# A change to a kernel

A Trainium2 kernel in raw Bass. Each change is traced through the code before it is run; then its result is given, and at the end why.

## The inputs

From the reference program:

~~~python
kernel_name = 'mk_cond_seq_d2_seqx_r2_ed7e4c'
~~~

The reference program's inputs, by name, type and shape:

~~~text
x: float32 [128, 128, 1024]
itok_B_1_2: int32 [128]
L0_cond_W_down: float32 [3, 1024, 512]
L0_cond_b_down: float32 [3, 512]
L0_cond_W_up: float32 [3, 512, 1024]
L0_cond_b_up: float32 [3, 1024]
L0_cond_gamma: float32 [3, 1024]
L0_cond_beta: float32 [3, 1024]
L1_cond_W_down: float32 [3, 1024, 512]
L1_cond_b_down: float32 [3, 512]
L1_cond_W_up: float32 [3, 512, 1024]
L1_cond_b_up: float32 [3, 1024]
L1_cond_ln_w: float32 [3, 1024]
L1_cond_ln_b: float32 [3, 1024]
~~~

## The kernel

This version passes the check below. Parts that the changes do not touch are left out, as marked.

~~~python
import concourse.bass as bass
import numpy as np
from concourse import mybir
from contextlib import ExitStack
NB = 128
H = 1024
K = 512
NP = NB // 2 + 1
NSLOT = 2 * NP
NPH = 2 * NP
XB = 6
M = 6
EPS = 1e-5
class Pair:
    def __init__(self, c, j=None):
        self.c, self.j = c, j
    def __add__(self, d):
        return Pair(self.c + d, self.j)
    def exists(self):
        return self.j is not None or 0 <= self.c < NPH
    def first(self):
        return self.j is None and self.c == 0
    def last(self):
        return self.j is None and self.c == NPH - 1
    def layer(self):
        return int(self.c >= NP)
    def times(self, per, plus=0):
        n = per * self.c + plus
        return n if self.j is None else self.j * (per * M) + n
    def slot(self, e):
        return 2 * (self.c % (XB // 2)) + e
    def lap(self, n):
        k = self.c // n + 1
        return k if self.j is None else self.j * (M // n) + k
def routed_adapters(nc, x, xB, itok, Wd, bd, Wu, bu, ga, be, out):
    fp32 = mybir.dt.float32
    fp32r = mybir.dt.float32r
    i32 = mybir.dt.int32
    ALU = mybir.AluOpType
    ACT = mybir.ActivationFunctionType
    ctx = ExitStack()
    with ctx:
        def sb(name, shape, dt=fp32):
            return ctx.enter_context(nc.sbuf_tensor(name, shape, dt))
        def pb(name, shape):
            return ctx.enter_context(nc.psum_tensor(name, shape, fp32))
        def sem(name):
            return ctx.enter_context(nc.semaphore(name))
# ... lines 49 to 56 left out
        cbu = sb("cbu", [128, H])
# ... lines 58 to 80 left out
        c_first = sb("c_first", [1, 1], i32)
        c_q = sb("c_q", [1, NPH + 2], i32)
        c_new = sb("c_new", [1, NPH + 1], i32)
        c_near = sb("c_near", [1, NPH + 2], i32)
        c_far = sb("c_far", [1, NPH + 2], i32)
        rf, tf, kf, rq = (xt[:, 0, (NB + 1) * n:(NB + 1) * (n + 1)] for n in range(4))
        less, z0, z1 = (xt[:, 1, NB * n:NB * (n + 1)] for n in range(3))
        m0, m1, oneh = (xt[:, 2, NSLOT * n:NSLOT * (n + 1)] for n in range(3))
        pD = [pb("pD0", [128, K]), pb("pD1", [128, K])]
        bX = [pb("bX0", [128, K]), pb("bX1", [128, K])]
        bZ = pb("bZ", [128, K])
# ... lines 92 to 96 left out
        io = xt[:, 5, 0:NSLOT + 1].bitcast(i32)
        htok = nc.dram_tensor("htok", [2, 128, K], fp32).ap()
        mid = nc.dram_tensor("mid", [NSLOT, 128, H], fp32).ap()
        s_it, s_io, s_id, s_p, s_first, s_oh, s_pc, s_ctl, s_far = (sem(n) for n in (
            "s_it", "s_io", "s_id", "s_p", "s_first", "s_oh", "s_pc", "s_ctl", "s_far"))
        s_rd0 = [sem(f"s_rd0{k}") for k in range(4)]
        s_rd = sem("s_rd")
        s_ru = sem("s_ru")
        f_rd = sem("f_rd")
        f_ru = sem("f_ru")
        s_bd = sem("s_bd")
        s_bu = sem("s_bu")
        s_gb = sem("s_gb")
        s_bz = sem("s_bz")
        s_cb = sem("s_cb")
        s_cg = sem("s_cg")
        s_seen = sem("s_seen")
# ... lines 114 to 118 left out
        s_wd = [sem(f"s_wd{k}") for k in range(2)]
        s_wuh = sem("s_wuh")
        s_wul = sem("s_wul")
        s_wu = [sem(f"s_wu{k}") for k in range(2)]
        s_sub = sem("s_sub")
        s_xq = [sem(f"s_xq{k}") for k in range(2)]
        s_x = [sem(f"s_x{k}") for k in range(XB)]
# ... lines 126 to 152 left out
        def count(eng, s, p, per, plus):
            if p.exists():
                eng.wait_ge(s, p.times(per, plus))
        def steps(eng, body, low, high, ahead, behind):
            for first in (behind, NP + 5):
                for c in range(low, first):
                    body(Pair(c))
                turns = (first // NP * NP + NP - ahead - first) // M
                with eng.Fori(0, turns) as j:
                    for m in range(M):
                        body(Pair(first + m, j))
                low = first + M * turns
            for c in range(low, high):
                body(Pair(c))
        def halves(begin, end):
            def body(i):
                end(i + -1)
                begin(i)
            return body
        def plain_steps(eng, body, low, high):
            for c in range(low, M):
                body(Pair(c))
# ... lines 175 to 180 left out
        def blocks_landed(eng, p, e):
            if p.layer() == 0:
                eng.wait_ge(s_xq[e], p.times(16, 16))
            else:
                eng.wait_ge(s_xq[e], p.times(64, 64 - 48 * NP))
        def turned(eng, p, e):
            eng.wait_ge(s_T, p.times(2, e + 1 - 2 * NP))
        def when(eng, flags, p, do):
            if p.exists() and not p.first():
                with eng.If(eng.value_load(flags[0:1, bass.ds(p.times(1), 1)], min_val=0, max_val=1) == 1):
                    do(p)
        def when_new(eng, p, do):
            if p.first():
                do(p)
            else:
                when(eng, c_new, p, do)
        class Phases:
            def __init__(self, eng, name, begun=0):
                self.eng = eng
                self.reg = eng.alloc_register(name)
                eng.reg_mov(self.reg, begun)
            def next(self):
                before = self.eng.snap(self.reg)
                self.eng.reg_add(self.reg, self.reg, 1)
                return before
        def fetch_down(eng, row, c):
            eng.wait_ge(f_rd, c + 1)
            eng.dma_start(rwd[:, :, :].rearrange("p k n -> p (k n)"), Wd[row, :, :].rearrange("a p n -> (a p) n"))\
               .then_inc(s_rd, 16)
        def fetch_up(eng, row, c):
            eng.wait_ge(f_ru, c + 1)
            eng.dma_start(rwu[:, :, :, :, :].rearrange("p g c n k -> p (g c n k)"),
                          Wu[row, :, :].rearrange("a p n -> (a p) n")).then_inc(s_ru, 16)
# ... lines 214 to 217 left out
        def _(eng):
# ... lines 219 to 221 left out
            def adapter(p):
                return bass.ds(eng.value_load(c_q[0:1, bass.ds(p.times(1), 1)], min_val=0, max_val=5), 1)
# ... lines 224 to 230 left out
            def up_biases(p):
                row = adapter(p)
                count(eng, s_sz, p + -1, 1, 1)
                eng.dma_start(cbu[:, :], bu[row, :].broadcast_to([128, H])).then_inc(s_bu, 16)
# ... lines 235 to 239 left out
            def load_blocks(p, e):
                if not p.exists():
                    return
                if p.layer() == 0:
                    o = item(p, e)
                    count(eng, s_xl, p + -1, 2, e + 1)
                    eng.dma_start(xq[:, e, :, :].rearrange("p b n -> p (b n)"),
                                  xB[bass.ds(o, 1), :, :].rearrange("a p n -> (a p) n")).then_inc(s_xq[e], 16)
                else:
                    o = p.times(2, e - 2 * NP)
                    if (p + -1).layer() == 0:
                        count(eng, s_xl, p + -1, 2, e + 1)
                    else:
                        turned(eng, p + -1, e)
                    for a in range(4):
                        eng.dma_start(xq[32 * a:32 * a + 32, e, :, :],
                                      mid[bass.ds(o, 1), :, 256 * a:256 * a + 256]
                                      .rearrange("a (b j) n -> (a j) b n", j=32)).then_inc(s_xq[e], 16)
            def load_rows(p, e):
                if p.exists():
                    k = p.slot(e)
                    o = item(p, e) if p.layer() == 0 else p.times(2, e - 2 * NP)
                    if (p + -3).exists():
                        eng.wait_ge(s_st[k], (p + -3).lap(3) * 16)
                    eng.dma_start(xt[:, k, :], (x if p.layer() == 0 else mid)[bass.ds(o, 1), :, :]
                                  .rearrange("a p n -> (a p) n")).then_inc(s_x[k], 16)
# ... lines 266 to 277 left out
            def store(p, e):
                if p.last():
                    store_last(p, e)
                elif p.exists():
                    k = p.slot(e)
                    o = p.times(2, e) if p.layer() == 0 else item(p, e)
                    if p.layer() == 1 and e == 1:
                        eng.wait_ge(s_st[p.slot(0)], p.lap(3) * 16)
                        eng.sem_inc(s_alone, 1)
                    count(eng, s_o, p, 2, e + 1)
                    eng.dma_start((mid if p.layer() == 0 else out)[bass.ds(o, 1), :, :].rearrange("a p n -> (a p) n"),
                                  xt[:, k, :]).then_inc(s_st[k], 16)
            def store_h(p, e):
                if p.exists():
                    if (p + -1).exists():
                        eng.wait_ge(s_hq[e], (p + -1).times(64, 64))
                        eng.sem_inc(s_alone, 1)
                    count(eng, s_hg, p, 2, e + 1)
                    eng.dma_start(htok[e, :, :], hg[:, e, :]).then_inc(s_hs[e], 16)
            def load_h(p, e):
                if p.exists():
                    count(eng, s_H, p + -1, 2, e + 1)
                    eng.sem_inc(s_alone, 1)
                    eng.wait_ge(s_hs[e], p.times(16, 16))
                    for a in range(4):
                        eng.dma_start(hq[32 * a:32 * a + 32, e, :, :],
                                      htok[e, :, 128 * a:128 * a + 128].rearrange("(b j) n -> j b n", j=32))\
                           .then_inc(s_hq[e], 16)
            eng.wait_ge(s_first, 1)
            row = bass.ds(eng.value_load(c_first[0:1, 0:1], min_val=0, max_val=2), 1)
            eng.dma_start(cbd[:, :], bd[row, :].broadcast_to([128, K])).then_inc(s_bd, 16)
            eng.wait_ge(f_rd, 1)
            for q in range(4):
                eng.dma_start(rwd[:, 2 * q:2 * q + 2, :].rearrange("p k n -> p (k n)"),
                              Wd[row, :, 2 * K * q:2 * K * q + 2 * K].rearrange("a p n -> (a p) n")).then_inc(s_rd0[q], 16)
            eng.wait_ge(s_ctl, 1)
            def step(i):
                u, v, w, z = i + -3, i + -1, i + -2, i + -4
                load_h(v, 0)
                store_h(v, 1)
                load_blocks(i + 1, 1)
                load_h(v, 1)
                if not (i + 1).first():
                    when_new(eng, i + 1, down_bias)
                load_rows(w, 0)
                load_rows(w, 1)
                store(z, 0)
                store_h(i, 0)
                load_blocks(i + 2, 0)
                store(z, 1)
                when_new(eng, u, gains)
                if i.first():
                    up_biases(i)
                if not v.first():
                    when_new(eng, v, up_biases)
            steps(eng, step, -1, NPH + 4, 2, 6)
            for k in range(4):
                p = Pair(NPH - 3 + k // 2)
                eng.wait_ge(s_st[p.slot(k % 2)], p.lap(3) * 16)
# ... lines 337 to 339 left out
        def _(eng):
            eng.iota(io[:, 0:NSLOT], pattern=[[1, NSLOT]], base=0, channel_multiplier=0).then_inc(s_io, 1)
            eng.iota(io[:, NSLOT:NSLOT + 1], pattern=[[1, 1]], base=0, channel_multiplier=1).then_inc(s_io, 1)
            eng.memset(mhalf[:, :], -0.5).then_inc(s_id, 1)
            eng.memset(rooth[:, :], float(H) ** 0.5).then_inc(s_id, 1)
            eng.memset(zero[:, :], 0.0).then_inc(s_zero, 1)
            eng.wait_ge(s_id, 2)
            eng.wait_ge(s_ctl, 1)
            pg = Phases(eng, "pl_gb")
            def take_gb(p):
                eng.wait_ge(s_gb, pg.next() * 32 + 32)
                eng.sem_inc(s_seen, 1)
            def norm(p):
# ... lines 353 to 360 left out
            def norm_last(p, e):
                n = 2 * (p.c % 2) + e
                count(eng, s_var, p, 1, e + 1)
                eng.tensor_tensor(rstd[:, n:n + 1], var[:, n:n + 1], mhalf[:, 0:1], ALU.pow).then_inc(s_rs, 1)
                count(eng, s_rs, p, 2, 2 * e + 1)
                eng.tensor_tensor(rstd[:, n:n + 1], rstd[:, n:n + 1], rooth[:, 0:1], ALU.mult).then_inc(s_rs, 1)
            def shift(p, e):
                if p.exists():
                    k = p.slot(e)
                    count(eng, s_z, p, 2, e + 1)
                    eng.tensor_tensor(xt[:, k, :], xt[:, k, :], cgb[:, 1, :], ALU.add).then_inc(s_o, 1)
            def sums(p):
                if p.exists():
                    a1, a2 = hT[:, 0, 0:256], hT[:, 0, 256:512]
                    b1, b2 = hT[:, 1, 0:256], hT[:, 1, 256:512]
                    count(eng, s_hl, p + -1, 4, 3)
                    count(eng, s_H, p, 2, 2)
                    eng.tensor_tensor(cs[:, 0, :], b1, b2, ALU.add).then_inc(s_S, 1)
                    count(eng, s_S, p, 4, 1)
                    eng.tensor_tensor(cs[:, 1, :], cs[:, 0, :], a1, ALU.subtract).then_inc(s_S, 1)
                    eng.tensor_tensor(cs[:, 2, :], a1, b1, ALU.subtract).then_inc(s_S, 1)
                    count(eng, s_S, p, 4, 2)
                    eng.tensor_tensor(cs[:, 3, :], a2, cs[:, 1, :], ALU.subtract).then_inc(s_S, 1)
            def step(i):
                w, z = i + -2, i + -4
                sums(w)
                if z.exists():
                    when_new(eng, z, take_gb)
                    eng.sem_inc(s_cg, 1)
                if z.last():
                    norm_last(z, 0)
                    norm_last(z, 1)
                else:
                    norm(z)
                    shift(z, 0)
                    shift(z, 1)
            plain_steps(eng, step, 0, NPH + 4)
        @block.tensor
        def _(eng):
            eng.wait_ge(s_zero, 1)
            for bank in pD:
                last = eng.matmul(bank[:, :], zero[:, 0:128], zero[:, 0:K], start=True, stop=True)
            last.then_inc(s_bits, 1)
            eng.wait_ge(s_oh, 2)
            eng.matmul(pC[0:1, 0:NSLOT], jf[:, :], oneh[:, :], start=True, stop=True)
            eng.matmul(pC[0:1, NSLOT:2 * NSLOT], rf[:, NB:NB + 1], oneh[:, :], start=False, stop=True,
                       skip_group_check=True).then_inc(s_pc, 1)
            for bank in bX + [bZ]:
                last = eng.matmul(bank[:, :], zero[:, 0:128], zero[:, 0:K], start=True, stop=True)
            last.then_inc(s_bits, 1)
            def down(i, e, q):
                if i.exists():
# ... lines 413 to 421 left out
                    if e == 1:
                        last.then_inc(s_Db, 1)
                    elif q == 3:
                        last.then_inc(s_Da, 1)
            def product(u, n, left, bank, start=False):
                if u.exists():
                    count(eng, s_wu[n // 4], u, 1, 1)
                    for c in range(2):
                        for m, (a, w) in enumerate(((hh, wuh), (hh, wul), (hl, wuh))):
                            last = eng.matmul(bank[:, :], a[:, left, 128 * c:128 * c + 128], w[:, n, c, :],
                                              start=(start and c == 0 and m == 0), stop=(c == 1 and m == 2),
                                              skip_group_check=True)
                    last.then_inc(s_P, 1)
            def step(i):
                u = i + -3
                X = bX[u.c % 2]
                count(eng, s_hl, u, 4, 1)
                count(eng, s_sx, u, 1, 1)
                product(u, 0, 0, X)
                down(i, 0, 0)
                count(eng, s_hl, u, 4, 2)
                count(eng, s_sz, u, 1, 1)
                product(u, 1, 1, bZ)
                down(i, 0, 1)
                count(eng, s_v, u, 7, 1)
                product(u, 2, 2, X)
                down(i, 0, 2)
                count(eng, s_hl, u, 4, 3)
                count(eng, s_v, u, 7, 2)
                product(u, 3, 4, bZ)
                down(i, 0, 3)
                count(eng, s_v, u, 7, 3)
                product(u, 4, 3, X)
                down(i, 1, 0)
                count(eng, s_hl, u, 4, 4)
                count(eng, s_v, u, 7, 4)
                product(u, 5, 5, bZ, True)
                down(i, 1, 1)
                count(eng, s_v, u, 7, 5)
                product(u, 6, 6, X)
                down(i, 1, 2)
                down(i, 1, 3)
            plain_steps(eng, step, 0, NPH + 3)
        @block.scalar
        def _(eng):
            eng.wait_ge(s_id, 2)
            eng.activation(gelu_set[:, :], mhalf[:, :], ACT.Gelu)
            eng.wait_ge(s_ctl, 1)
            eng.wait_ge(s_far, 1)
            fd = Phases(eng, "ac_fd", 1)
            fu = Phases(eng, "ac_fu", 1)
            pd = [Phases(eng, f"ac_pd{g}") for g in range(2)]
            pg = [Phases(eng, f"ac_pu{g}") for g in range(2)]
            def adapter(p):
                return bass.ds(eng.value_load(c_q[0:1, bass.ds(p.times(1), 1)], min_val=0, max_val=5), 1)
            def load_down(p):
                fetch_down(eng, adapter(p), fd.next())
            def load_up(p):
                fetch_up(eng, adapter(p), fu.next())
            def high_wd(p, c, q):
                count(eng, s_Db, p + -1, 4, q + 1)
                if p.first():
                    eng.wait_ge(s_rd0[q], 16)
                else:
                    eng.wait_ge(s_rd, c * 16)
                eng.activation(wdh[:, 2 * q:2 * q + 2, :], rwd[:, 2 * q:2 * q + 2, :], ACT.Copy).then_inc(s_wdh, 1)
            def take_wd_0(p):
                c = pd[0].next()
                high_wd(p, c, 0)
                high_wd(p, c, 1)
                eng.wait_ge(s_bd, c * 16 + 16)
                eng.sem_inc(s_seen, 1)
            def take_wd_1(p):
                c = pd[1].next()
                high_wd(p, c, 2)
                high_wd(p, c, 3)
            def high_wu(n, block):
                eng.activation(wuh[:, n, :, :], block, ACT.Copy).then_inc(s_wuh, 1)
            def take_wu_0(p):
                c = pg[0].next()
                count(eng, s_P, p + -1, 7, 4)
                eng.wait_ge(s_ru, c * 16 + 16)
                high_wu(0, b11)
                eng.wait_ge(s_sub, c * 4 + 1)
                high_wu(1, b12)
                eng.wait_ge(s_sub, c * 4 + 2)
                high_wu(2, t2)
                high_wu(3, b22)
            def take_wu_2(p):
                c = pg[1].next()
                eng.wait_ge(s_sub, c * 4 + 4)
                count(eng, s_P, p + -1, 7, 7)
                high_wu(4, b11)
                high_wu(5, b21)
                high_wu(6, t4)
            def high_x(p, e):
                if p.exists():
                    if p.layer() == 0:
                        blocks_landed(eng, p, e)
                        src = xq[:, e, :, :].rearrange("p b n -> p (b n)")
                    else:
                        turned(eng, p, e)
                        src = xT[:, :]
                    if e == 0:
                        count(eng, s_Da, p + -1, 1, 1)
                    else:
                        count(eng, s_Db, p + -1, 4, 4)
                    eng.activation(xh[:, e, :], src, ACT.Copy).then_inc(s_xh, 1)
            def gelu(p, e):
                if p.exists():
                    if e == 0:
                        count(eng, s_Da, p, 1, 1)
                    else:
                        count(eng, s_Db, p, 4, 4)
                    if (p + -1).exists():
                        eng.wait_ge(s_hs[e], (p + -1).times(16, 16))
                    eng.activation(hg[:, e, :], pD[e][:, :], ACT.Gelu).then_inc(s_hg, 1)
            def seed_d(p, e):
                if p.exists():
                    if p.first():
                        eng.wait_ge(s_bits, 1)
                    count(eng, s_hg, p + -1, 2, e + 1)
                    eng.activation(pD[e][:, :], cbd[:, :], ACT.Copy).then_inc(s_sd, 1)
            def seed_x(p):
                if p.exists():
                    if p.first():
                        eng.wait_ge(s_bits, 2)
                    count(eng, s_cb, p, 1, 1)
                    count(eng, s_v, p + -2, 7, 7)
                    eng.activation(bX[p.c % 2][:, :], cbu[:, 0:K], ACT.Copy).then_inc(s_sx, 1)
            def seed_z(p):
                if p.exists():
                    if p.first():
                        eng.wait_ge(s_bits, 2)
                    count(eng, s_cb, p, 1, 1)
                    count(eng, s_v, p + -1, 7, 6)
                    eng.activation(bZ[:, :], cbu[:, K:H], ACT.Copy).then_inc(s_sz, 1)
            def high_h(w, g):
                u = w + -1
                if w.exists():
                    count(eng, s_P, u, 7, 2 * g + 1)
                    if g == 0:
                        count(eng, s_H, w, 2, 1)
                        dst, src = hh[:, 0, :], hT[:, 0, 0:256]
                    elif g == 3:
                        count(eng, s_H, w, 2, 2)
                        dst, src = hh[:, 5:7, :], hT[:, :, 256:512]
                    else:
                        count(eng, s_S, w, 4, 2 * g)
                        dst, src = hh[:, 2 * g - 1:2 * g + 1, :], cs[:, 2 * g - 2:2 * g, :]
                    eng.activation(dst, src, ACT.Copy).then_inc(s_hh, 1)
            def square(u, e, m):
                if u.exists():
                    b = u.c % 2
                    n = 2 * b + e
                    k = 2 * e + m
                    if m == 0:
                        count(eng, s_nm, u, 2, e + 1)
                    count(eng, s_sq, u, 4, k)
                    eng.activation(junk[:, :], xt[:, u.slot(e), K * m:K * m + K], ACT.Square, bias=nmean[:, n:n + 1],
                                   accum_out=ssq[:, b, m, e:e + 1]).then_inc(s_sq, 1)
            def normal(p, e):
                if p.exists() and not p.last():
                    n, k = 2 * (p.c % 2) + e, p.slot(e)
                    count(eng, s_rs, p, 2, 2)
                    count(eng, s_n, p, 2, e + 1)
                    eng.activation(xt[:, k, :], xt[:, k, :], ACT.Copy, scale=rstd[:, n:n + 1]).then_inc(s_z, 1)
            def begin(i):
                when_new(eng, i, take_wd_1)
                high_x(i, 1)
                gelu(i + -1, 1)
                seed_d(i, 1)
                high_h(i + -2, 0)
                if i.first():
                    fetch_up(eng, adapter(i), 0)
                when_new(eng, i + -3, take_wu_2)
                if i.j is None and i.c == 2:
                    take_wu_0(Pair(0))
                when(eng, c_near, i + -2, load_up)
                when(eng, c_far, i, load_up)
                when(eng, c_near, i + 1, load_down)
                when(eng, c_far, i + 2, load_down)
            def end(i):
                u, w = i + -3, i + -2
                high_h(w, 1)
                normal(u + -1, 0)
                high_x(i + 1, 0)
                gelu(i, 0)
                high_h(w, 2)
                when(eng, c_new, w, take_wu_0)
                when_new(eng, i + 1, take_wd_0)
                seed_d(i + 1, 0)
                normal(u + -1, 1)
                seed_x(w)
                seed_z(w)
                square(u, 0, 0)
                square(u, 0, 1)
                high_h(w, 3)
                square(u, 1, 0)
                square(u, 1, 1)
            steps(eng, halves(begin, end), -1, NPH + 5, 0, 5)
        @block.vector
        def _(eng):
            chain = [0]
            def link(ins):
                chain[0] += 1
                ins.then_inc(s_p, 1)
                eng.wait_ge(s_p, chain[0])
            n0, n1, par0, par1, own, pos, edge = (ct[:, n:n + 1] for n in range(7))
            eng.sem_inc(f_rd, 1)
            eng.sem_inc(f_ru, 1)
            eng.wait_ge(s_it, 32)
            eng.wait_ge(s_io, 2)
            eng.tensor_copy(jf[:, :], io[:, NSLOT:NSLOT + 1]).then_inc(s_oh, 1)
            link(eng.tensor_scalar(tf[:, :], it[:, :], 0.0, 3.0, ALU.is_lt, ALU.mult))
            link(eng.tensor_tensor(tf[:, :], tf[:, :], it[:, :], ALU.add))
            link(eng.tensor_scalar(rf[:, :], tf[:, :], 0.0, 2.0, ALU.max, ALU.min))
            eng.tensor_copy(c_first[:, :], rf[0:1, 0:1]).then_inc(s_first, 1)
            link(eng.tensor_scalar(rq[:, :], rf[:, :], rf[:, 0:1], None, ALU.subtract))
            link(eng.tensor_scalar(tf[:, :], rq[:, :], 0.0, 3.0, ALU.is_lt, ALU.mult))
# ... lines 642 to 657 left out
            link(eng.tensor_copy(ct[:, 2:4], ci[:, :]))
            eng.tensor_scalar(m0[:, :], io[:, 0:NSLOT], n0, par0, ALU.is_ge, ALU.mult).then_inc(s_p, 1)
            chain[0] += 1
            link(eng.tensor_scalar(edge, n1, n0, par0, ALU.add, ALU.add))
            eng.tensor_tensor(m0[:, :], io[:, 0:NSLOT], m0[:, :], ALU.subtract).then_inc(s_p, 1)
            chain[0] += 1
            link(eng.tensor_scalar(m1[:, :], io[:, 0:NSLOT], edge, par1, ALU.is_ge, ALU.mult))
            link(eng.tensor_tensor(m0[:, :], m0[:, :], m1[:, :], ALU.subtract))
            eng.tensor_scalar(oneh[:, :], m0[:, :], float(NB - 1), pos, ALU.min, ALU.is_equal).then_inc(s_oh, 1)
            eng.wait_ge(s_pc, 1)
            heads = pC[0:1, NSLOT:2 * NSLOT].rearrange("p (n two) -> p n two", two=2)[:, :, 0]
            eng.tensor_copy(c_ord[:, :], pC[0:1, 0:NSLOT])
# ... lines 670 to 672 left out
            link(eng.tensor_scalar(c_q[:, NP:NPH], heads, 3.0, None, ALU.add))
            eng.tensor_tensor(c_new[:, 1:NPH], c_q[:, 1:NPH], c_q[:, 0:NPH - 1], ALU.not_equal).then_inc(s_ctl, 1)
            eng.wait_ge(s_ctl, 1)
            eng.memset(c_near[:, 0:1], 0)
            eng.memset(c_near[:, NPH:NPH + 2], 0)
            eng.memset(c_far[:, NPH:NPH + 2], 0)
            eng.tensor_tensor(c_near[:, 1:2], c_new[:, 1:2], c_new[:, 0:1], ALU.min)
            link(eng.tensor_tensor(c_near[:, 2:NPH], c_new[:, 1:NPH - 1], c_new[:, 0:NPH - 2], ALU.max))
            link(eng.tensor_tensor(c_near[:, 2:NPH], c_near[:, 2:NPH], c_new[:, 2:NPH], ALU.min))
            eng.tensor_tensor(c_far[:, 0:NPH], c_new[:, 0:NPH], c_near[:, 0:NPH], ALU.subtract).then_inc(s_far, 1)
            eng.wait_ge(s_far, 1)
            pd = [Phases(eng, f"ve_pd{g}") for g in range(2)]
            pt = Phases(eng, "ve_pt")
            pg = [Phases(eng, f"ve_pu{g}") for g in range(2)]
            def low_wd(c, q):
                eng.wait_ge(s_wdh, c * 4 + (q + 1))
                s = slice(2 * q, 2 * q + 2)
                eng.tensor_tensor(wdl[:, s, :], rwd[:, s, :], wdh[:, s, :].bitcast(fp32), ALU.subtract)\
                   .then_inc(s_wdl, 1)
            def take_wd_0(p):
                c = pd[0].next()
                low_wd(c, 0)
                low_wd(c, 1)
                eng.wait_ge(s_wdl, c * 4 + 2)
                eng.sem_inc(s_seen, 1)
            def take_wd_1(p):
                c = pd[1].next()
                low_wd(c, 2)
                low_wd(c, 3)
                eng.wait_ge(s_wdl, c * 4 + 4)
                eng.sem_inc(f_rd, 1)
            def low_wu(c, n, block):
                eng.wait_ge(s_wuh, c + (n + 1))
                eng.tensor_tensor(wul[:, n, :, :], block, wuh[:, n, :, :].bitcast(fp32), ALU.subtract)\
                   .then_inc(s_wul, 1)
            def factors(p):
                c = pt.next()
                eng.wait_ge(s_ru, c * 16 + 16)
                eng.tensor_tensor(b12, b12, b11, ALU.subtract).then_inc(s_sub, 1)
                eng.wait_ge(s_sub, c * 4 + 1)
                eng.tensor_tensor(t2, b22, b12, ALU.subtract).then_inc(s_sub, 1)
                eng.wait_ge(s_sub, c * 4 + 2)
                eng.tensor_tensor(t4, b21, t2, ALU.subtract).then_inc(s_sub, 1)
            def take_wu_0(p):
                c = pg[0].next()
                eng.wait_ge(s_bu, c * 16 + 16)
                eng.tensor_tensor(cbu[:, K:H], cbu[:, K:H], cbu[:, 0:K], ALU.subtract).then_inc(s_bz, 1)
                low_wu(c * 7, 0, b11)
                low_wu(c * 7, 1, b12)
                low_wu(c * 7, 2, t2)
                low_wu(c * 7, 3, b22)
                eng.wait_ge(s_wul, c * 7 + 1)
                eng.tensor_tensor(b11, t2, b11, ALU.subtract).then_inc(s_sub, 1)
                eng.wait_ge(s_wul, c * 7 + 4)
                eng.sem_inc(s_seen, 1)
                eng.wait_ge(s_bz, c + 1)
                eng.sem_inc(s_seen, 1)
            def take_wu_2(p):
                c = pg[1].next()
                low_wu(c * 7, 4, b11)
                low_wu(c * 7, 5, b21)
                low_wu(c * 7, 6, t4)
                eng.wait_ge(s_wul, c * 7 + 7)
                eng.sem_inc(f_ru, 1)
            def ready(p, s):
                if p.exists():
                    eng.sem_inc(s, 1)
            def transpose_x(p, e):
                if p.exists() and p.layer() == 1:
                    blocks_landed(eng, p, e)
                    if e == 0:
                        count(eng, s_xl, p + -1, 2, 2)
                    else:
                        count(eng, s_xl, p, 2, 1)
                    eng.transpose(xT[:, :].rearrange("p (k b j) -> p k b j", b=4, j=32),
                                  xq[:, e, :, :].rearrange("p b (k i) -> p k b i", i=32)).then_inc(s_T, 1)
            def low_x(p, e):
                if p.exists():
                    src = xT[:, :] if p.layer() == 1 else xq[:, e, :, :].rearrange("p b n -> p (b n)")
                    count(eng, s_xh, p, 2, e + 1)
                    eng.tensor_tensor(xl[:, e, :], src, xh[:, e, :].bitcast(fp32), ALU.subtract).then_inc(s_xl, 1)
            def transpose_h(p, e):
                if p.exists():
                    eng.wait_ge(s_hq[e], p.times(64, 64))
                    count(eng, s_S, p + -1, 4, 4)
                    count(eng, s_hl, p + -1, 4, 4)
                    eng.transpose(hT[:, e, :].rearrange("p (k b j) -> p k b j", b=4, j=32),
                                  hq[:, e, :, :].rearrange("p b (k i) -> p k b i", i=32)).then_inc(s_H, 1)
            def low_h(w, g):
                if w.exists():
                    if g == 0:
                        blocks, src = hl[:, 0, :], hT[:, 0, 0:256]
                        high = hh[:, 0, :]
                    elif g == 3:
                        blocks, src, high = hl[:, 5:7, :], hT[:, :, 256:512], hh[:, 5:7, :]
                    else:
                        n = 2 * g - 1
                        blocks, high = hl[:, n:n + 2, :], hh[:, n:n + 2, :]
                        src = cs[:, n - 1:n + 1, :]
                    count(eng, s_hh, w, 4, g + 1)
                    eng.tensor_tensor(blocks, src, high.bitcast(fp32), ALU.subtract).then_inc(s_hl, 1)
            def half(u, e, n):
                return xt[:, u.slot(e), K * n:K * n + K]
            def onto(u, n, bank, e, m):
                if u.exists():
                    if n < 3:
                        eng.wait_ge(s_x[u.slot(e)], u.lap(3) * 16)
                    count(eng, s_P, u, 7, n)
                    eng.tensor_tensor(half(u, e, m), bank[:, :], half(u, e, m), ALU.add).then_inc(s_v, 1)
            def last_onto(u, n, bank, e, m, after):
                if u.exists():
                    b = u.c % 2
                    if after is not None:
                        count(eng, s_v, u, 7, after)
                    count(eng, s_P, u, 7, n)
                    eng.scalar_tensor_tensor(out=half(u, e, m), in0=bank[:, :], scalar=1.0, in1=half(u, e, m),
                                             op0=ALU.mult, op1=ALU.add,
                                             accum_out=ys[:, b, 2 * e + m:2 * e + m + 1]).then_inc(s_v, 1)
            def mean(u, e, n):
                if u.exists():
                    b = u.c % 2
                    count(eng, s_v, u, 7, n)
                    eng.tensor_scalar(nmean[:, 2 * b + e:2 * b + e + 1], ys[:, b, 2 * e:2 * e + 1],
                                      ys[:, b, 2 * e + 1:2 * e + 2], -1.0 / H, ALU.add, ALU.mult).then_inc(s_nm, 1)
            def variance(u):
                if u.exists():
                    b = u.c % 2
                    count(eng, s_sq, u, 4, 4)
                    eng.scalar_tensor_tensor(out=var[:, 2 * b:2 * b + 2], in0=ssq[:, b, 0, :], scalar=H * EPS,
                                             in1=ssq[:, b, 1, :], op0=ALU.add, op1=ALU.add).then_inc(s_var, 1)
            def scale(u, e):
                if u.exists():
                    n, k = 2 * (u.c % 2) + e, u.slot(e)
                    count(eng, s_sq, u, 4, 2 * e + 2)
                    count(eng, s_cg, u, 1, 1)
                    eng.scalar_tensor_tensor(out=xt[:, k, :], in0=xt[:, k, :], scalar=nmean[:, n:n + 1],
                                             in1=cgb[:, 0, :], op0=ALU.add, op1=ALU.mult).then_inc(s_n, 1)
# ... lines 810 to 814 left out
            def finish(u, e):
                n, k = 2 * (u.c % 2) + e, u.slot(e)
                count(eng, s_n, u, 2, e + 1)
                count(eng, s_rs, u, 2, 2 * e + 2)
                for m in range(2):
                    h = slice(K * m, K * m + K)
                    eng.scalar_tensor_tensor(out=xt[:, k, h], in0=xt[:, k, h], scalar=rstd[:, n:n + 1],
                                             in1=cgb[:, 1, h], op0=ALU.mult, op1=ALU.add).then_inc(s_f, 1)
            def last_rows(u):
                variance_last(u, 0)
                scale(u, 0)
                variance_last(u, 1)
                finish(u, 0)
                scale(u, 1)
                finish(u, 1)
            def begin(i):
                u, w = i + -3, i + -2
                transpose_h(w, 0)
                transpose_h(w, 1)
                when_new(eng, i, take_wd_1)
                ready(i, s_wd[1])
                onto(u, 1, bX[u.c % 2], 0, 0)
                low_x(i, 1)
                onto(u, 2, bZ, 1, 1)
                low_h(w, 0)
                if i.j is None and i.c == 2:
                    take_wu_0(Pair(0))
            def end(i):
                u, w = i + -3, i + -2
                X = bX[u.c % 2]
                if (u + -1).last():
                    last_rows(u + -1)
                    return
                if u.last():
                    variance(u + -1)
                onto(u, 3, X, 0, 1)
                when_new(eng, u, take_wu_2)
                ready(u, s_wu[1])
                when(eng, c_near, w, factors)
                if not u.last():
                    variance(u + -1)
                scale(u + -1, 0)
                scale(u + -1, 1)
                low_h(w, 1)
                last_onto(u, 4, bZ, 0, 1, 3)
                transpose_x(i + 1, 0)
                last_onto(u, 5, X, 1, 1, 2)
                low_x(i + 1, 0)
                last_onto(u, 6, bZ, 0, 0, 1)
                mean(u, 0, 6)
                when(eng, c_new, w, take_wu_0)
                ready(w, s_cb)
                ready(w, s_wu[0])
                transpose_x(i + 1, 1)
                when(eng, c_far, i + -1, factors)
                when_new(eng, i + 1, take_wd_0)
                ready(i + 1, s_wd[0])
                low_h(w, 2)
                last_onto(u, 7, X, 1, 0, None)
                mean(u, 1, 7)
                low_h(w, 3)
                if i.j is None and i.c == 1:
                    factors(Pair(0))
            steps(eng, halves(begin, end), -1, NPH + 5, 0, 5)
_OUT = ((NB, 128, H), "float32")
def kernel(x, itok_B_1_2, L0_cond_W_down, L0_cond_b_down, L0_cond_W_up, L0_cond_b_up, L0_cond_gamma, L0_cond_beta,
           L1_cond_W_down, L1_cond_b_down, L1_cond_W_up, L1_cond_b_up, L1_cond_ln_w, L1_cond_ln_b):
# ... lines 882 to 898 left out
    for name, a in given.items():
        a = np.ascontiguousarray(a)
        arrays[f"in_{name}"] = a
        args.append(nc.dram_tensor(f"in_{name}", a.shape, mybir.dt.from_np(a.dtype), kind="ExternalInput").ap())
    out = nc.dram_tensor("out_0", _OUT[0], mybir.dt.from_np(np.dtype(_OUT[1])), kind="ExternalOutput").ap()
# ... lines 904 to 907 left out
~~~

## The check

Each version is built for the chip and then run in the instruction-level simulator with its race detector on. The run must end, and the outputs must be finite and agree with the reference within bounds. A version can fail by a data race, a semaphore race, a deadlock, NaN or inf, wrong values, a read of memory that it has not written, or a refusal by the build. The simulator fills memory that was never written with NaN and refuses most reads of bytes that still belong to an earlier tile.

## Change 1, to the kernel above

~~~diff
--- before.py
+++ after.py
@@ -81,8 +81,8 @@
         c_first = sb("c_first", [1, 1], i32)
         c_q = sb("c_q", [1, NPH + 2], i32)
         c_new = sb("c_new", [1, NPH + 1], i32)
-        c_near = sb("c_near", [1, NPH + 2], i32)
-        c_far = sb("c_far", [1, NPH + 2], i32)
+        c_near = sb("c_near", [1, NPH], i32)
+        c_kind = sb("c_kind", [1, NPH + 2], i32)
         rf, tf, kf, rq = (xt[:, 0, (NB + 1) * n:(NB + 1) * (n + 1)] for n in range(4))
         less, z0, z1 = (xt[:, 1, NB * n:NB * (n + 1)] for n in range(3))
         m0, m1, oneh = (xt[:, 2, NSLOT * n:NSLOT * (n + 1)] for n in range(3))
@@ -97,8 +97,8 @@
         io = xt[:, 5, 0:NSLOT + 1].bitcast(i32)
         htok = nc.dram_tensor("htok", [2, 128, K], fp32).ap()
         mid = nc.dram_tensor("mid", [NSLOT, 128, H], fp32).ap()
-        s_it, s_io, s_id, s_p, s_first, s_oh, s_pc, s_ctl, s_far = (sem(n) for n in (
-            "s_it", "s_io", "s_id", "s_p", "s_first", "s_oh", "s_pc", "s_ctl", "s_far"))
+        s_it, s_io, s_id, s_p, s_first, s_oh, s_pc, s_ctl, s_kind = (sem(n) for n in (
+            "s_it", "s_io", "s_id", "s_p", "s_first", "s_oh", "s_pc", "s_ctl", "s_kind"))
         s_rd0 = [sem(f"s_rd0{k}") for k in range(4)]
         s_rd = sem("s_rd")
         s_ru = sem("s_ru")
@@ -119,7 +119,7 @@
         s_wd = [sem(f"s_wd{k}") for k in range(2)]
         s_wuh = sem("s_wuh")
         s_wul = sem("s_wul")
-        s_wu = [sem(f"s_wu{k}") for k in range(2)]
+        s_wu = [sem(f"s_wu{k}") for k in range(3)]
         s_sub = sem("s_sub")
         s_xq = [sem(f"s_xq{k}") for k in range(2)]
         s_x = [sem(f"s_x{k}") for k in range(XB)]
@@ -185,15 +185,27 @@
                 eng.wait_ge(s_xq[e], p.times(64, 64 - 48 * NP))
         def turned(eng, p, e):
             eng.wait_ge(s_T, p.times(2, e + 1 - 2 * NP))
-        def when(eng, flags, p, do):
-            if p.exists() and not p.first():
-                with eng.If(eng.value_load(flags[0:1, bass.ds(p.times(1), 1)], min_val=0, max_val=1) == 1):
+        class Kinds:
+            def __init__(self, eng, name):
+                self.eng = eng
+                self.regs = [eng.alloc_register(f"{name}{k}") for k in range(M)]
+            def read(self, p):
+                if p.exists():
+                    self.eng.reg_load(self.regs[p.c % M], c_kind[0:1, bass.ds(p.times(1), 1)])
+            def when_far(self, p, do):
+                if p.exists() and not p.first():
+                    with self.eng.If(self.eng.snap(self.regs[p.c % M]) == 1):
+                        do(p)
+            def when_near(self, p, do):
+                if p.exists() and not p.first():
+                    with self.eng.If(self.eng.snap(self.regs[p.c % M]) == 2):
+                        do(p)
+            def when_new(self, p, do):
+                if p.first():
                     do(p)
-        def when_new(eng, p, do):
-            if p.first():
-                do(p)
-            else:
-                when(eng, c_new, p, do)
+                elif p.exists():
+                    with self.eng.If(self.eng.snap(self.regs[p.c % M]) >= 1):
+                        do(p)
         class Phases:
             def __init__(self, eng, name, begun=0):
                 self.eng = eng
@@ -311,25 +323,28 @@
                 eng.dma_start(rwd[:, 2 * q:2 * q + 2, :].rearrange("p k n -> p (k n)"),
                               Wd[row, :, 2 * K * q:2 * K * q + 2 * K].rearrange("a p n -> (a p) n")).then_inc(s_rd0[q], 16)
             eng.wait_ge(s_ctl, 1)
+            eng.wait_ge(s_kind, 1)
+            kinds = Kinds(eng, "sp_kind")
             def step(i):
                 u, v, w, z = i + -3, i + -1, i + -2, i + -4
+                kinds.read(i + 1)
                 load_h(v, 0)
                 store_h(v, 1)
                 load_blocks(i + 1, 1)
                 load_h(v, 1)
                 if not (i + 1).first():
-                    when_new(eng, i + 1, down_bias)
+                    kinds.when_new(i + 1, down_bias)
                 load_rows(w, 0)
                 load_rows(w, 1)
                 store(z, 0)
                 store_h(i, 0)
                 load_blocks(i + 2, 0)
                 store(z, 1)
-                when_new(eng, u, gains)
+                kinds.when_new(u, gains)
                 if i.first():
                     up_biases(i)
                 if not v.first():
-                    when_new(eng, v, up_biases)
+                    kinds.when_new(v, up_biases)
             steps(eng, step, -1, NPH + 4, 2, 6)
             for k in range(4):
                 p = Pair(NPH - 3 + k // 2)
@@ -345,7 +360,9 @@
             eng.memset(zero[:, :], 0.0).then_inc(s_zero, 1)
             eng.wait_ge(s_id, 2)
             eng.wait_ge(s_ctl, 1)
+            eng.wait_ge(s_kind, 1)
             pg = Phases(eng, "pl_gb")
+            kinds = Kinds(eng, "pl_kind")
             def take_gb(p):
                 eng.wait_ge(s_gb, pg.next() * 32 + 32)
                 eng.sem_inc(s_seen, 1)
@@ -385,7 +402,8 @@
                 w, z = i + -2, i + -4
                 sums(w)
                 if z.exists():
-                    when_new(eng, z, take_gb)
+                    kinds.read(z)
+                    kinds.when_new(z, take_gb)
                     eng.sem_inc(s_cg, 1)
                 if z.last():
                     norm_last(z, 0)
@@ -425,7 +443,7 @@
                         last.then_inc(s_Da, 1)
             def product(u, n, left, bank, start=False):
                 if u.exists():
-                    count(eng, s_wu[n // 4], u, 1, 1)
+                    count(eng, s_wu[min(n // 2, 2)], u, 1, 1)
                     for c in range(2):
                         for m, (a, w) in enumerate(((hh, wuh), (hh, wul), (hl, wuh))):
                             last = eng.matmul(bank[:, :], a[:, left, 128 * c:128 * c + 128], w[:, n, c, :],
@@ -467,10 +485,12 @@
             eng.wait_ge(s_id, 2)
             eng.activation(gelu_set[:, :], mhalf[:, :], ACT.Gelu)
             eng.wait_ge(s_ctl, 1)
-            eng.wait_ge(s_far, 1)
+            eng.wait_ge(s_kind, 1)
+            kinds = Kinds(eng, "ac_kind")
             fd = Phases(eng, "ac_fd", 1)
             fu = Phases(eng, "ac_fu", 1)
             pd = [Phases(eng, f"ac_pd{g}") for g in range(2)]
+            pb = Phases(eng, "ac_pb")
             pg = [Phases(eng, f"ac_pu{g}") for g in range(2)]
             def adapter(p):
                 return bass.ds(eng.value_load(c_q[0:1, bass.ds(p.times(1), 1)], min_val=0, max_val=5), 1)
@@ -478,6 +498,9 @@
                 fetch_down(eng, adapter(p), fd.next())
             def load_up(p):
                 fetch_up(eng, adapter(p), fu.next())
+            def bias_landed(p):
+                eng.wait_ge(s_bd, pb.next() * 16 + 16)
+                eng.sem_inc(s_seen, 1)
             def high_wd(p, c, q):
                 count(eng, s_Db, p + -1, 4, q + 1)
                 if p.first():
@@ -489,8 +512,6 @@
                 c = pd[0].next()
                 high_wd(p, c, 0)
                 high_wd(p, c, 1)
-                eng.wait_ge(s_bd, c * 16 + 16)
-                eng.sem_inc(s_seen, 1)
             def take_wd_1(p):
                 c = pd[1].next()
                 high_wd(p, c, 2)
@@ -587,33 +608,36 @@
                     count(eng, s_n, p, 2, e + 1)
                     eng.activation(xt[:, k, :], xt[:, k, :], ACT.Copy, scale=rstd[:, n:n + 1]).then_inc(s_z, 1)
             def begin(i):
-                when_new(eng, i, take_wd_1)
+                kinds.read(i + 2)
+                kinds.when_new(i, take_wd_1)
                 high_x(i, 1)
                 gelu(i + -1, 1)
                 seed_d(i, 1)
                 high_h(i + -2, 0)
                 if i.first():
                     fetch_up(eng, adapter(i), 0)
-                when_new(eng, i + -3, take_wu_2)
+                kinds.when_new(i + -3, take_wu_2)
                 if i.j is None and i.c == 2:
                     take_wu_0(Pair(0))
-                when(eng, c_near, i + -2, load_up)
-                when(eng, c_far, i, load_up)
-                when(eng, c_near, i + 1, load_down)
-                when(eng, c_far, i + 2, load_down)
             def end(i):
                 u, w = i + -3, i + -2
+                kinds.when_near(w, load_up)
+                kinds.when_far(i, load_up)
+                kinds.when_near(i + 1, load_down)
+                kinds.when_far(i + 2, load_down)
                 high_h(w, 1)
                 normal(u + -1, 0)
                 high_x(i + 1, 0)
                 gelu(i, 0)
                 high_h(w, 2)
-                when(eng, c_new, w, take_wu_0)
-                when_new(eng, i + 1, take_wd_0)
+                if not w.first():
+                    kinds.when_new(w, take_wu_0)
+                kinds.when_new(i + 1, bias_landed)
                 seed_d(i + 1, 0)
                 normal(u + -1, 1)
                 seed_x(w)
                 seed_z(w)
+                kinds.when_new(i + 1, take_wd_0)
                 square(u, 0, 0)
                 square(u, 0, 1)
                 high_h(w, 3)
@@ -674,16 +698,17 @@
             eng.tensor_tensor(c_new[:, 1:NPH], c_q[:, 1:NPH], c_q[:, 0:NPH - 1], ALU.not_equal).then_inc(s_ctl, 1)
             eng.wait_ge(s_ctl, 1)
             eng.memset(c_near[:, 0:1], 0)
-            eng.memset(c_near[:, NPH:NPH + 2], 0)
-            eng.memset(c_far[:, NPH:NPH + 2], 0)
+            eng.memset(c_kind[:, NPH:NPH + 2], 0)
             eng.tensor_tensor(c_near[:, 1:2], c_new[:, 1:2], c_new[:, 0:1], ALU.min)
             link(eng.tensor_tensor(c_near[:, 2:NPH], c_new[:, 1:NPH - 1], c_new[:, 0:NPH - 2], ALU.max))
             link(eng.tensor_tensor(c_near[:, 2:NPH], c_near[:, 2:NPH], c_new[:, 2:NPH], ALU.min))
-            eng.tensor_tensor(c_far[:, 0:NPH], c_new[:, 0:NPH], c_near[:, 0:NPH], ALU.subtract).then_inc(s_far, 1)
-            eng.wait_ge(s_far, 1)
+            eng.tensor_tensor(c_kind[:, 0:NPH], c_new[:, 0:NPH], c_near[:, 0:NPH], ALU.add).then_inc(s_kind, 1)
+            eng.wait_ge(s_kind, 1)
+            kinds = Kinds(eng, "ve_kind")
             pd = [Phases(eng, f"ve_pd{g}") for g in range(2)]
             pt = Phases(eng, "ve_pt")
-            pg = [Phases(eng, f"ve_pu{g}") for g in range(2)]
+            pb = Phases(eng, "ve_pb")
+            pg = [Phases(eng, f"ve_pu{g}") for g in range(3)]
             def low_wd(c, q):
                 eng.wait_ge(s_wdh, c * 4 + (q + 1))
                 s = slice(2 * q, 2 * q + 2)
@@ -713,22 +738,28 @@
                 eng.tensor_tensor(t2, b22, b12, ALU.subtract).then_inc(s_sub, 1)
                 eng.wait_ge(s_sub, c * 4 + 2)
                 eng.tensor_tensor(t4, b21, t2, ALU.subtract).then_inc(s_sub, 1)
+            def bias(p):
+                c = pb.next()
+                eng.wait_ge(s_bu, c * 16 + 16)
+                eng.tensor_tensor(cbu[:, K:H], cbu[:, K:H], cbu[:, 0:K], ALU.subtract).then_inc(s_bz, 1)
+                eng.wait_ge(s_bz, c + 1)
+                eng.sem_inc(s_seen, 1)
             def take_wu_0(p):
                 c = pg[0].next()
-                eng.wait_ge(s_bu, c * 16 + 16)
-                eng.tensor_tensor(cbu[:, K:H], cbu[:, K:H], cbu[:, 0:K], ALU.subtract).then_inc(s_bz, 1)
                 low_wu(c * 7, 0, b11)
                 low_wu(c * 7, 1, b12)
+                eng.wait_ge(s_wul, c * 7 + 2)
+                eng.sem_inc(s_seen, 1)
+            def take_wu_1(p):
+                c = pg[1].next()
                 low_wu(c * 7, 2, t2)
                 low_wu(c * 7, 3, b22)
                 eng.wait_ge(s_wul, c * 7 + 1)
                 eng.tensor_tensor(b11, t2, b11, ALU.subtract).then_inc(s_sub, 1)
                 eng.wait_ge(s_wul, c * 7 + 4)
                 eng.sem_inc(s_seen, 1)
-                eng.wait_ge(s_bz, c + 1)
-                eng.sem_inc(s_seen, 1)
             def take_wu_2(p):
-                c = pg[1].next()
+                c = pg[2].next()
                 low_wu(c * 7, 4, b11)
                 low_wu(c * 7, 5, b21)
                 low_wu(c * 7, 6, t4)
@@ -829,49 +860,53 @@
                 finish(u, 1)
             def begin(i):
                 u, w = i + -3, i + -2
-                transpose_h(w, 0)
-                transpose_h(w, 1)
-                when_new(eng, i, take_wd_1)
-                ready(i, s_wd[1])
-                onto(u, 1, bX[u.c % 2], 0, 0)
-                low_x(i, 1)
-                onto(u, 2, bZ, 1, 1)
-                low_h(w, 0)
-                if i.j is None and i.c == 2:
-                    take_wu_0(Pair(0))
-            def end(i):
-                u, w = i + -3, i + -2
                 X = bX[u.c % 2]
                 if (u + -1).last():
                     last_rows(u + -1)
                     return
+                kinds.read(i + 1)
+                transpose_h(w, 0)
+                transpose_h(w, 1)
+                onto(u, 1, X, 0, 0)
+                kinds.when_new(i, take_wd_1)
+                ready(i, s_wd[1])
+                low_x(i, 1)
+                onto(u, 2, bZ, 1, 1)
+                low_h(w, 0)
                 if u.last():
                     variance(u + -1)
                 onto(u, 3, X, 0, 1)
-                when_new(eng, u, take_wu_2)
-                ready(u, s_wu[1])
-                when(eng, c_near, w, factors)
+                kinds.when_new(u, take_wu_2)
+                ready(u, s_wu[2])
+                kinds.when_near(w, factors)
                 if not u.last():
                     variance(u + -1)
                 scale(u + -1, 0)
                 scale(u + -1, 1)
-                low_h(w, 1)
                 last_onto(u, 4, bZ, 0, 1, 3)
                 transpose_x(i + 1, 0)
                 last_onto(u, 5, X, 1, 1, 2)
+                kinds.when_new(w, bias)
+                ready(w, s_cb)
                 low_x(i + 1, 0)
                 last_onto(u, 6, bZ, 0, 0, 1)
                 mean(u, 0, 6)
-                when(eng, c_new, w, take_wu_0)
-                ready(w, s_cb)
+            def end(i):
+                u, w = i + -3, i + -2
+                if (u + -1).last():
+                    return
+                low_h(w, 1)
+                transpose_x(i + 1, 1)
+                kinds.when_new(w, take_wu_0)
                 ready(w, s_wu[0])
-                transpose_x(i + 1, 1)
-                when(eng, c_far, i + -1, factors)
-                when_new(eng, i + 1, take_wd_0)
+                low_h(w, 2)
+                last_onto(u, 7, bX[u.c % 2], 1, 0, None)
+                mean(u, 1, 7)
+                kinds.when_far(i + -1, factors)
+                kinds.when_new(w, take_wu_1)
+                ready(w, s_wu[1])
+                kinds.when_new(i + 1, take_wd_0)
                 ready(i + 1, s_wd[0])
-                low_h(w, 2)
-                last_onto(u, 7, X, 1, 0, None)
-                mean(u, 1, 7)
                 low_h(w, 3)
                 if i.j is None and i.c == 1:
                     factors(Pair(0))
~~~

### Trace

1. The hunks, in order.
 - Buffers: `c_near` shrinks to NPH entries. `c_far` becomes `c_kind` with NPH + 2 entries.
 - Semaphores: `s_far` becomes `s_kind`. `s_wu` grows from two to three.
 - `when` and `when_new` become class `Kinds`, with six registers per engine indexed `p.c % M`.
 - SP and Pool: both wait on `s_kind` and read kinds into registers.
 - PE: `product` waits `s_wu[min(n // 2, 2)]`.
 - ACT: `bias_landed` is split from `take_wd_0`, the four load calls move from `begin` to `end`, and `take_wd_0` moves after `seed_z`.
 - Vector preamble: `c_kind` is `c_new + c_near`.
 - Vector: `bias` is split from `take_wu_0`, which also splits into `take_wu_0` and `take_wu_1`.
 - Vector steps: much of `end(i)` moves into `begin(i)`, including `transpose_x(i + 1, 0)` and `low_x(i + 1, 0)`. The call `steps(eng, halves(begin, end), -1, NPH + 5, 0, 5)` is not touched.

2. Kind values. `c_near[k]` is a min with `c_new[k]`, so the sum is 0 (old), 1 (far) or 2 (near). `== 1`, `== 2` and `>= 1` match the old far, near and new flags. The tail `c_kind[:, NPH:NPH + 2]` is memset before the add that increments `s_kind`. ACT reads up to pair i + 2, where i is at most 129 inside a loop, so entry 131 is the last of 132. In bounds and written.

3. Do six registers suffice? ACT loads `i + 2` and uses back to `i + -3`, a window of exactly six distinct residues. `end(i - 1)` runs before `begin(i)` reads, and its oldest use is i - 3. SP loads `i + 1` and uses back to i - 3; vector does the same. ACT never loads pair 0, but `p.first()` acts without the register. The loop turn equals M = 6, so residues stay fixed. This closes. The registers are changed by `reg_load`, and `snap` takes each value afresh.

4. Startup: can the new `s_kind` waits on SP and Pool block the chain that produces it? Vector needs `s_it`, `s_io` and `s_pc`. Pool issues its iotas and memsets before the wait, and PE needs `s_zero` and `s_oh`. SP's `c_first` work also precedes its wait. No cycle.

5. Weights. Products 0 and 1 use `s_wu[0]`, raised after `take_wu_0` waits `s_wul >= c*7 + 2`. Products 2 and 3 use `s_wu[1]`, raised after `c*7 + 4`. Products 4 to 6 use `s_wu[2]`, after `c*7 + 7`. The indices agree.

6. `s_sub` order: could `when_far(i + -1, factors)` run ahead of `take_wu_1(w)` and disturb its four counts? Pair i - 1 is far only if pairs i - 2 and i - 3 are old, so `take_wu_1(w)` is then empty. A near pair w has its factors in `begin(i)`, after `take_wu_1` of pair i - 3 in `end(i - 1)`. Consistent.

7. Moved ACT loads: vector `begin(i)` waits `s_ru` in `factors(w)`, whose DMA ACT now issues at the head of `end(i)`. That DMA needs `f_ru`, which vector raises in `take_wu_2(u)` just before. ACT `begin(i)` needs vector only as far as `transpose_h(w, 0)` and earlier halves. No cycle there in a middle trip.

8. `bias(w)` in `begin(i)` needs SP's `up_biases(i - 2)`, the last act of SP step i - 1, which waits `s_sz` from ACT `end(i - 1)`. That half needs only vector `end(i - 1)` and earlier. This closes too.

9. The moved `i + 1` calls against the loop limits. `Pair.layer()` is `int(self.c >= NP)`, decided while the code is emitted, with `c` the first-turn index. `steps` therefore must stop a `Fori` before any index used in the body crosses into the other layer; `ahead` holds that margin. For vector, `ahead` is 0 and `behind` is 5, with NP = 65. The first loop has `turns = (0 + 65 - 0 - 5) // 6 = 10`, covering pairs 5 to 64.

10. Was 0 right before? The loop body is `end(i + -1)` then `begin(i)`. The old `transpose_x(i + 1, 0)` sat in `end`, so in body(64) it ran for pair 64. The old `begin` used at most pair i. The greatest index was 64, still layer 0, and pair 65 came in body(65), emitted straight with `j` None. ACT's `high_x(i + 1, 0)` is still in `end`, so its limit still holds.

11. Now body(64), the tenth turn with m = 5: `begin(Pair(10, j))` calls `transpose_x(i + 1, 0)` with `Pair(11, j)`. At j = 9 that is pair 9*6 + 11 = 65, the first pair of layer 1. The emitted test `p.layer() == 1` sees c = 11 and gives 0, so no transpose was emitted and no increment of `s_T` occurs. Next `low_x(i + 1, 0)` is emitted with the `xq` source and `count(eng, s_xh, p, 2, e + 1)`, a wait for `s_xh >= 2*65 + 1 = 131`.

12. Who supplies increment 131 of `s_xh`? Increments 1 to 130 belong to pairs 0 to 64. The next is ACT `high_x(Pair(65), 0)` in `end(64)`, run in body(65), outside the loop. There `layer()` is 1, so it first does `turned(eng, p, e)`: `s_T >= 2*65 + 0 + 1 - 130 = 1`. The only increment of `s_T` is in `transpose_x`. None has run: all earlier pairs are layer 0, and pair 65's was dropped in step 11.

13. Can another `transpose_x` free ACT? The next is `transpose_x(Pair(65), 1)` in vector `end(64)`, which follows the blocked `low_x` in vector's own stream. So vector waits for `s_xh` 131 from ACT, and ACT waits for `s_T` 1 from vector. SP's loaded blocks do not break this, since SP increments neither semaphore. The cycle does not depend on data or timing.

14. The second loop, pairs 70 to 129, likewise reaches pair 130 in `begin(129)` with `exists()` true because `j` is set: a second fault of the same kind, never reached.

15. Weighing: the lines left out do not bear on this cycle, and the rest of the reordering traced clean. The simulated run is expected to stop at the boundary from layer 0 to layer 1, before any wrong value from the mistaken `xq` source is stored. The forecast is a deadlock.

Verdict before the run: it deadlocks (chance of passing: 3 in 100).

### Result

The version deadlocked.

~~~text
DeadlockException: Deadlock detected!
simulate(): machine quiescent with 7 timeline(s) still parked — deadlock:
  Core 0: DVE waits for ACT, ACT waits for DVE.
  The program has branches, so an instruction said to be still to come may never run.
  Core 0: DVE is stuck at I-16901 (TensorTensor, kernel.py:784): s_xh (Sem152) is 130 and must be >= 131. ACT I-11135 (Activation, kernel.py:550) would add 1, but comes 1 instruction after I-11134, where ACT is stuck; 21 more instructions would add to it.
  Core 0: ACT is stuck at I-11134 (EventSemaphore, just before kernel.py:550): s_T (Sem151) is 0 and must be >= 1. DVE I-16915 (StreamTranspose, kernel.py:778) would add 1, but comes 8 instructions after I-16901, where DVE is stuck; 21 more instructions would add to it.
  Core 0: SP is stuck at I-2723 (DMACopy, kernel.py:308): s_hg (Sem157) is 128 and must be >= 129. ACT I-11138 (Activation, kernel.py:559) would add 1, but comes 3 instructions after I-11134, where ACT is stuck; 23 more instructions would add to it.
  Core 0: PL is stuck at I-6063 (TensorTensor, kernel.py:388): s_z (Sem175) is 121 and must be >= 122. ACT I-11188 (Activation, kernel.py:609) would add 1, but comes 24 instructions after I-11134, where ACT is stuck; 28 more instructions would add to it.
  Core 0: PE is stuck at I-7591 (EventSemaphore, just before kernel.py:449): s_sx (Sem166) is 62 and must be >= 63. ACT I-11191 (Activation, kernel.py:572) would add 1, but comes 26 instructions after I-11134, where ACT is stuck; 13 more instructions would add to it.
~~~

## Trying a fix

Steps 11 to 13 found it: DVE's `s_xh` 130 short of 131 is `low_x` of pair 65; ACT's `s_T` 0 short of 1 is its missing transpose. Vector needs `ahead` 1; that also mends step 14's slip. ACT still calls `high_x(i + 1, 0)` in `end`.

~~~diff
--- before.py
+++ after.py
@@ -911,5 +911,5 @@
                 if i.j is None and i.c == 1:
                     factors(Pair(0))
-            steps(eng, halves(begin, end), -1, NPH + 5, 0, 5)
+            steps(eng, halves(begin, end), -1, NPH + 5, 1, 5)
 _OUT = ((NB, 128, H), "float32")
 def kernel(x, itok_B_1_2, L0_cond_W_down, L0_cond_b_down, L0_cond_W_up, L0_cond_b_up, L0_cond_gamma, L0_cond_beta,
~~~

Each vector loop now has 59 // 6 = 9 turns, over pairs 5 to 58 and 70 to 123. With one pair ahead they reach 59 and 124, so pairs 65 and 130 are judged in straight code. Register residues stay fixed, because straight code also uses `p.c % M`. The risk is a race or a wait cycle in layer 1 that the deadlock hid; retracing the moved calls found none, so a pass is likely. Chance of passing: 88 in 100.

The patched version passed the check.

The run confirms the cure: pairs 65 and 130 are now judged in straight code, and no hidden race or wait cycle showed; the patched version was not run on a chip. It writes no new wait into the source and keeps every moved call. It gives up one turn of each vector loop, nine in place of ten, so six more pairs per layer are emitted straight. No other printed call needs the same mend.

## Why change 1 failed

The rule is in the code: `layer()` is fixed while code is emitted, from `c` alone, so a `Fori` body must not rely on `layer()` for a pair that crosses into the other layer in a later turn. `ahead` has to cover the farthest pair ahead for which the body relies on such a fixed test. ACT's flag reads at `i + 2` need no such margin: they test no layer, and the tail of `c_kind` is zero. Before the change both calls stood in `end`, which runs one pair late, so `ahead` 0 was enough.

A chip would hang too (not run), because both engines wait on semaphores that only the other would raise.

The trace in hindsight. The forecast was right. Steps 9 to 13 decided it, though step 9 is too strict where it says "any index used in the body": ACT reads flags at `i + 2` with `ahead` 0, past the layer boundary, and the patched version passes. Step 2 depends partly on left-out lines for `c_new[0:1]`, and step 4 for the load behind `s_it`; the runs passed that startup. Step 14's second fault was never reached. It stands in the code, since `begin` for pair 129 would treat pair 130 as existing. The patched version removes it: its second loop ends at pair 123 and reaches 124. The failing run shows that the moved loads and `bias` did not stop the run before pair 65; the patched version's pass shows that they did not stop it after that pair either.

To carry over. When a call on pair `i + 1` moves from the delayed half to the leading half of a software-pipelined loop, recompute the highest pair the loop's last turn reaches, and check it against every test that is fixed while the body is emitted, such as `layer()` and `exists()`.
